# A change to a kernel

A Trainium2 kernel in raw Bass. Each change is traced through the code before it is run; then its result is given, and at the end why.

## The inputs

The reference program's inputs, by name, type and shape:

~~~text
x: float32 [6250, 128]
src: int32 [206250]
dst: int32 [206250]
edge_weight: float32 [206250]
L0_gnn_W: float32 [128, 128]
L0_gnn_W_gate: float32 [128, 1]
L0_gnn_b_gate: float32 [1]
L1_gnn_W: float32 [128, 128]
L1_gnn_b: float32 [128]
L2_gnn_W_msg: float32 [256, 128]
L2_gnn_b_msg: float32 [128]
L2_gnn_W_upd: float32 [256, 128]
L2_gnn_b_upd: float32 [128]
L3_gnn_hyperedge_weight: float32 [6250]
L3_gnn_W: float32 [128, 128]
L3_gnn_b: float32 [128]
L3_gnn_gamma: float32 [128]
L3_gnn_beta: float32 [128]
~~~

## The kernel

This version passes the check below. Parts that the changes do not touch are left out, as marked.

~~~python
from contextlib import ExitStack
import concourse.bass as bass
import numpy as np
from concourse import mybir
from concourse.bass import IndirectOffsetOnAxis
F32, I32, BF16, F16 = mybir.dt.float32, mybir.dt.int32, mybir.dt.bfloat16, mybir.dt.float16
ALU = mybir.AluOpType
ACT = mybir.ActivationFunctionType
AX = mybir.AxisListType
P = 128
NODES, EDGES = 6250, 206250
TILES = -(-NODES // P)
LAST = NODES - (TILES - 1) * P
WD = 2
WCOLS = WD * TILES
GROUPS = 25
WINDOWS = GROUPS * P
HOT = 8
# ... lines 19 to 25 stand in the diff
ROWS = P * SAMPLES
PADDED = ROWS * ALIGN + P
NO_NODE = 16384
FITS = P // ALIGN - 1
LOW = 2048.0
WIDE = P + 2
# ... lines 32 to 40 stand in the diff
        return t[:, j]
    return t[:, bass.ds(j, 1)].rearrange("p a f -> p (a f)")
def slab(t, j):
    if isinstance(j, int):
        return t[j]
    return t[bass.ds(j, 1)].rearrange("a p n -> (a p) n")
def on(j, lag=0):
# ... lines 48 to 57 stand in the diff
        body(j, 0, j)
    with eng.Fori(0, (TILES - peel) // SLOTS) as k:
        for u in range(SLOTS):
# ... lines 61 to 74 stand in the diff
    def __call__(self, ins):
        self.n += 1
        ins.then_inc(self.sem, 1)
        self.eng.wait_ge(self.sem, self.start + self.n)
def gnn_kernel(nc, x, src, dst, edge_weight, w0, wg0, bg0, w1, b1, wm, bm, wu, bu, hyper, w3, b3, gamma, beta, out):
    ctx = ExitStack()
    with ctx:
        sems = {}
        def s(name):
            if name not in sems:
                sems[name] = ctx.enter_context(nc.semaphore(name))
            return sems[name]
        place = [16512]
        def at(name, shape, dt, offset):
            size = int(np.prod(shape[1:])) * ESIZE[dt]
            return nc.alloc_sbuf_tensor_at(name, shape, dt, offset=offset), offset + -(-size // 32) * 32
        def keep(name, shape, dt):
            t, place[0] = at(name, shape, dt, place[0])
            return t
        src_pad = nc.dram_tensor("src_pad", (PADDED,), I32).ap()
# ... lines 95 to 105 stand in the diff
        w_h = keep("w_h", [P, 2, P], F32)
        w_s = keep("w_s", [P, P], F32)
        b1s = keep("b1s", [P, P], F32)
        bus = keep("bus", [P, P], F32)
        bmu = keep("bmu", [P, P], F32)
        cols = keep("cols", [P, 8], F32)
# ... lines 112 to 117 left out
        binv = keep("binv", [P, TILES], F32)
        hyp = keep("hyp", [P, TILES], F32)
        t49 = keep("t49", [P, 3, TILES], F32)
        small = keep("small", [P, SLOTS, 8], F32)
# ... lines 122 to 151 stand in the diff
        diff, o = at("diff", [P, P], I32, o)
# ... lines 153 to 159 stand in the diff
        hs0, o = at("hs0", [P, SLOTS, P], F32, o)
        hts0, o = at("hts0", [P, SLOTS, P], F32, o)
        assert o <= nc.sbuf_usable_end, o
# ... lines 163 to 169 stand in the diff
        hrow, o = at("hrow", [P, SLOTS, P], F32, o)
        upd, o = at("upd", [P, SLOTS, 2, P], F32, o)
        hbig, o2 = at("hbig", [P, 2, SET, P], F32, o)
        dbig, _ = at("dbig", [P, 2, SET, P], F32, o2)
# ... lines 174 to 182 left out
        shift, g = at("shift", [P, TILES], F32, g)
        one_hot, g = at("one_hot", [P, P], F32, g)
        dinv, g = at("dinv", [P, TILES], F32, g)
# ... lines 186 to 192 stand in the diff
            return bass.AP(ap.tensor, 0, [[0, P], [1, n]])
# ... lines 194 to 207 stand in the diff
                sp.dma_start(b[0:EDGES].rearrange("(a b) -> a b", a=15), a.rearrange("(a b) -> a b", a=15)).then_inc(s("pad_in"), 16)
            sp.wait_ge(s("pads"), 2)
            for k, b in ((1, dst_pad), (0, src_pad), (0, w_pad)):
                sp.dma_start(vec(b[EDGES:PADDED]), pad_rows[0:1, k, :]).then_inc(s("pad_in"), 16)
            sp.dma_start(X[:, 0:TILES - 1, :], x[0:(TILES - 1) * P].rearrange("(i p) f -> p i f", p=P)).then_inc(s("x_in"), 16)
            sp.wait_ge(s("x_zero"), 1)
            sp.dma_start(X[0:LAST, TILES - 1, :], x[(TILES - 1) * P:NODES]).then_inc(s("x_in"), 16)
            for to, of in ((w0g[:, 0:P], w0), (w0g[:, P:P + 1], wg0), (w3s[:], w3), (w_h[:, 0], wu[0:P]),
# ... lines 216 to 218 left out
                           (cols[:, 2:3], gamma.rearrange("(a b) -> a b", b=1)), (cols[:, 3:4], beta.rearrange("(a b) -> a b", b=1))):
                sp.dma_start(to, of).then_inc(s("weights_in"), 16)
            sp.wait_ge(s("x_zero"), 2)
            sp.dma_start(hrows[0:TILES - 1, :], hyper[0:(TILES - 1) * P].rearrange("(i p) -> i p", p=P)).then_inc(s("weights_in"), 16)
# ... lines 223 to 228 stand in the diff
                if general:
# ... lines 230 to 257 stand in the diff
                sp.dma_start(h_dram.rearrange("(i p) f -> p i f", p=P), rows_all[:]).then_inc(s("g_table"), 16)
                with sp.Fori(0, CHUNKS) as c:
                    sp.wait_ge(s("g_free"), c + (ph * (CHUNKS + 1) + 1))
                    for a, b in enumerate((src_pad, dst_pad, w_pad)):
                        sp.dma_start(edge_in[:, a:a + 1], b[bass.ds(c * P, P)].rearrange("(a b) -> a b", b=1)).then_inc(s("g_in"), 16)
# ... lines 263 to 272 stand in the diff
            g.memset(pad_rows[0:1, 0, :], 0).then_inc(s("pads"), 1)
            g.memset(pad_rows[0:1, 1, :], NO_NODE).then_inc(s("pads"), 1)
            g.memset(X[:, TILES - 1, :], 0.0).then_inc(s("x_zero"), 1)
            g.memset(hrows[:], 0.0).then_inc(s("x_zero"), 1)
            g.iota(diff[:], pattern=[[1, P]], base=0, channel_multiplier=-1).then_inc(s("iotas"), 1)
# ... lines 278 to 289 stand in the diff
                pool.wait_ge(s("meta"), GROUPS // 5)
                g.iota(gio[:], pattern=[[1, P]], base=0, channel_multiplier=0, allow_small_or_imprecise_dtypes=True)
                g.iota(shift[:], pattern=[[-P, TILES]], base=0, channel_multiplier=0, allow_small_or_imprecise_dtypes=True).then_inc(s("g_iotas"), 1)
# ... lines 293 to 301 left out
        def _(pe):
            mm, tr = nc.tensor.matmul, nc.tensor.transpose
# ... lines 304 to 308 left out
            tr(ps[:, 0, 2 * P:3 * P], wraw[:, 2], ident[:]).then_inc(s("w_ps"), 1)
# ... lines 310 to 312 left out
            mm(ps[:, 1, 2 * P:3 * P], wraw[:, 6], wraw[:, 3], start=True, stop=True).then_inc(s("w_ps"), 1)
            pe.wait_ge(s("hot_samples"), 1)
            for f in range(SAMPLES):
                last = mm(ps[:, 2, 0:GROUPS], hot_b[:, f, :], hot_g[:, f, :], start=f == 0, stop=f == SAMPLES - 1)
            last.then_inc(s("hist_ps"), 1)
            pe.wait_ge(s("hist"), 1)
# ... lines 319 to 325 stand in the diff
                    if later(j, 2):
                        pe.wait_ge(s("h0_copied"), j - 1)
                    tr(ps[:, 4 + c % 2, 0:P], hs0[:, c % SLOTS], ident[:]).then_inc(s("h0_turned"), 1)
                if on(j, 1):
                    t, d = j - 1, c - 1
                    pe.wait_ge(s("h0_copied"), t + 1)
                    if later(t, 2):
                        pe.wait_ge(s("h0_done"), t - 1)
                    mm(ps[:, 6 + d % 2, 0:P + 1], hts0[:, d % SLOTS], w0g[:], start=True, stop=True).then_inc(s("h0_mm"), 1)
            tiles_loop(pe, first_step, 1)
            with pe.Fori(0, GROUPS // 5) as k:
                for u in range(5):
                    n = k * 5 + u
                    pe.wait_ge(s("pre"), n + 1)
                    for a in range(3):
                        last = tr(ps[:, u, a * P:(a + 1) * P], pre[:, u, a], ident[:])
                    last.then_inc(s("turned"), 1)
            def general_sum(ph):
                with pe.Fori(0, CHUNKS) as c:
                    with pe.Fori(0, TILES) as j:
# ... lines 346 to 411 stand in the diff
                            pe.wait_ge(s(f"agg_ready{ph}"), t + 1)
                            if later(t, 2):
                                pe.wait_ge(s(f"aggt_ready{ph}"), t - 1)
# ... lines 415 to 417 left out
                            tr(ps[:, 4 + d % 2, 0:P], agg[:, d % SLOTS], ident[:]).then_inc(s(f"t_done{ph}"), 1)
                        if ph != 3 and on(j, 2):
# ... lines 420 to 424 left out
                            if ph == 1:
                                last = mm(o[:, 0:P], aggt[:, d % SLOTS, 0], w1t[:], start=True, stop=True)
                            elif ph == 2:
                                mm(o[:, 0:P], aggt[:, d % SLOTS, 0], w_s[:], start=True, stop=True)
                                last = mm(o[:, 0:2 * P], aggt[:, d % SLOTS, 1], w_h[:].rearrange("p a f -> p (a f)"), start=False, stop=True, skip_group_check=True)
                            else:
                                last = mm(o[:, 0:P], w3s[:], aggt[:, d % SLOTS, 0], start=True, stop=True)
                            last.then_inc(s(f"mm_done{ph}"), 1)
                    if general:
                        general_sum(ph)
                    else:
                        pe.wait_ge(s(f"h_ready{ph}"), SET if ph < 4 else TILES)
# ... lines 437 to 439 left out
            def last_step(j, k, c):
                if on(j):
# ... lines 442 to 444 left out
                    tr(ps[:, 4 + c % 2, 0:P], hrow[:, c % SLOTS], ident[:]).then_inc(s("y_turned"), 1)
            tiles_loop(pe, last_step, 0)
        @block.vector
        def _(dve):
# ... lines 449 to 455 stand in the diff
            dve.wait_ge(s("consts"), 1)
            dve.wait_ge(s("weights_in"), 16 * 17)
            v.tensor_scalar(wraw[:, 6], ones[:], cols[:, 0:1], None, ALU.mult)
# ... lines 459 to 466 left out
            ch = Chain(dve, s("dve"))
# ... lines 468 to 471 left out
            ch(v.tensor_scalar(smp[:, 1], runs, 8, None, ALU.logical_shift_right))
            ch(v.tensor_copy(smpf[:], smp[:]))
            v.tensor_tensor(hot_g[:], io_b[:, 0:GROUPS].unsqueeze(1).to_broadcast([P, SAMPLES, GROUPS]),
                            smpf[:, 1].unsqueeze(2).to_broadcast([P, SAMPLES, GROUPS]), ALU.is_equal)
# ... lines 476 to 493 stand in the diff
                c = Chain(dve, s(f"norm{ph}"))
                half = lambda a: stats[:, :, a]
                v.tensor_tensor(t49[:, 0], half(1), half(4), ALU.add)
                v.tensor_tensor(t49[:, 1], half(1), half(4), ALU.subtract)
# ... lines 498 to 500 left out
                v.scalar_tensor_tensor(t49[:, 1], t49[:, 1], 0.25, t49[:, 2], ALU.mult, ALU.add).then_inc(s(f"var{ph}"), 1)
                dve.wait_ge(s(f"std{ph}"), 1)
                c(v.reciprocal(rstd[:], t49[:, 1]))
                v.scalar_tensor_tensor(nmr[:], t49[:, 0], -0.5, rstd[:], ALU.mult, ALU.mult).then_inc(s(f"normed{ph}"), 1)
            dve.wait_ge(s("x_in"), 32)
            for j in range(TILES):
                last = v.bn_stats(stats[:, j], X[:, j])
            last.then_inc(s("stats0"), 1)
# ... lines 509 to 518 left out
            dve.wait_ge(s("h0_done"), TILES)
            with dve.Fori(0, GROUPS // 5) as k:
                for u in range(5):
# ... lines 522 to 527 left out
                    v.tensor_copy(pre[:, u, 2], field(2).bitcast(F32))
                    c(v.scalar_tensor_tensor(pre[:, u, 1], field(1), float(TILES), ri[:, u, 1], ALU.mult, ALU.add))
                    c(v.tensor_scalar(pre[:, u, 1], pre[:, u, 1], basef[:, bass.ds(n, 1)], -1.0, ALU.add, ALU.max))
# ... lines 531 to 548 stand in the diff
                c(v.tensor_copy(indeg[:], extra[:, :, 0]))
                v.tensor_scalar(t49[:, 0], indeg[:], 1.0, None, ALU.max)
                c(v.tensor_scalar(t49[:, 1], indeg[:], 0.0, None, ALU.is_gt))
                c(v.reciprocal(t49[:, 2], t49[:, 0]))
                c(v.tensor_tensor(binv[:], t49[:, 2], t49[:, 1], ALU.mult))
            def general_sum(ph):
                to, of = (0, 1) if ph in (0, 4) else (1, 0)
                v.memset(acc[:], 0.0).then_inc(s("g_free"), 1)
                dve.wait_ge(s("g_free"), ph * (CHUNKS + 1) + 1)
                with dve.Fori(0, CHUNKS) as n:
                    c = Chain(dve, s("g_chain"), (n + ph * CHUNKS) * 2)
                    dve.wait_ge(s("g_in"), (n + (ph * CHUNKS + 1)) * 48)
# ... lines 561 to 565 left out
                    v.tensor_scalar(pick[:], edge_in[:, of:of + 1], float(NODES - 1), None, ALU.min).then_inc(s("g_pick"), 1)
# ... lines 567 to 569 left out
                    with dve.Fori(0, TILES) as j:
                        v.tensor_scalar(one_hot[:], gio[:], keys[:, bass.ds(j + 2, 1)], keys[:, 1:2], ALU.is_equal, ALU.mult).then_inc(s("g_hot"), 1)
                        dve.wait_ge(s("g_mm"), (n + ph * CHUNKS) * TILES + j + 1)
                        v.tensor_tensor(row(acc, j), row(acc, j), ps[:, 0, 0:WIDE], ALU.add).then_inc(s("g_add"), 1)
                        dve.wait_ge(s("g_add"), (n + ph * CHUNKS) * TILES + j + 1)
            def layers(general):
                def hots(j, h):
                    b = h % 2
                    hot = j * TILE_HOTS + h
                    if not (isinstance(j, int) and j == 0 and h < 2):
# ... lines 580 to 586 stand in the diff
                                    meta_w[:, pairs].unsqueeze(3).to_broadcast([P, PAIRS, WEIGHTS, WCOLS, 2]), ALU.mult).then_inc(s("hot_ready"), 1)
                def add_four(t, b, g):
                    n, e = t * FOURS + g, (b + g) % 2
                    lo, hi = 4 * g, min(4 * g + 4, TILES)
                    dve.wait_ge(s("four_done"), n + 1)
# ... lines 592 to 602 stand in the diff
                if general:
                    dve.wait_ge(s("g_iotas"), 1)
                    v.memset(rows_all[:], 0.0).then_inc(s("g_zero"), 1)
                    dve.wait_ge(s("g_zero"), 1)
                    v.tensor_copy(rows_all[:, :, 0:P], H0[:]).then_inc(s("g_rows_all"), 1)
                    general_sum(0)
# ... lines 609 to 620 stand in the diff
                def split(ph):
                    if ph == 1:
                        counts_stored(dve)
                    for c in range(SET):
                        dve.wait_ge(s(f"split_h{ph}"), c + 1)
                        to = Ha[:, c * SET:(c + 1) * SET, 0:P]
                        v.tensor_copy(to, hbig[:, c % 2]).then_inc(s(f"split_hi{ph}"), 1)
# ... lines 628 to 630 left out
                        v.tensor_tensor(dbig[:, c % 2], hbig[:, c % 2], to, ALU.subtract).then_inc(s(f"split_d{ph}"), 1)
                for ph in (1, 2, 3, 4):
# ... lines 633 to 663 left out
                    def step(j, k, c, ph=ph):
# ... lines 665 to 674 left out
                        if on(j) and not general:
# ... lines 676 to 681 left out
                            elif ph == 3:
# ... lines 683 to 687 left out
                                hi = Hb[:, j, 0:P] if isinstance(j, int) else Hb[:, bass.ds(j, 1), 0:P].rearrange("p a f -> p (a f)")
# ... lines 689 to 730 left out
            flat = OT[:].rearrange("p i n -> p (i n)")
            lots = [(a, min(a + 512, NODES)) for a in range(0, NODES, 512)]
            for n, (a, z) in enumerate(lots):
                last = v.bn_stats(stats[:, n], flat[:, a:z])
# ... lines 735 to 749 left out
        def _(act):
# ... lines 751 to 759 left out
            def first_step(j, k, c):
# ... lines 761 to 764 left out
                if on(j, 2):
# ... lines 766 to 768 left out
                    a.activation(small[:, d % SLOTS, 0:1], o[:, P:P + 1], ACT.Sigmoid, bias=cols[:, 4:5]).then_inc(s("gated"), 1)
                    act.wait_ge(s("gated"), t + 1)
# ... lines 771 to 801 stand in the diff
                        if general:
                            with act.Fori(0, TILES) as i:
                                to = rows_all[:, bass.ds(i, 1), 0:P].rearrange("p a f -> p (a f)")
                                relu_row(to, i).then_inc(s("g_h"), 1)
                    if ph < 4 and not general:
                        if ph == 1:
                            counts_stored(act)
                        for c in range(SET + 1):
                            if c < SET:
                                if c >= 2:
                                    act.wait_ge(s(f"split_d{ph}"), c - 1)
                                for i in range(SET):
                                    last = relu_row(hbig[:, c % 2, i], c * SET + i)
                                last.then_inc(s(f"split_h{ph}"), 1)
                            if c:
                                act.wait_ge(s(f"split_d{ph}"), c)
                                a.activation(Ha[:, (c - 1) * SET:c * SET, P:2 * P], dbig[:, (c - 1) % 2], ACT.Copy, scale=LOW).then_inc(s(f"h_ready{ph}"), 1)
                    def step(j, k, c, ph=ph):
# ... lines 820 to 838 left out
                        if ph == 3 and on(j, 1):
                            t, d = j - 1, c - 1
                            act.wait_ge(s("e_rest"), t + 1)
                            lo = Hb[:, t, P:2 * P] if isinstance(t, int) else Hb[:, bass.ds(t, 1), P:2 * P].rearrange("p a f -> p (a f)")
# ... lines 843 to 875 left out
~~~

## The check

Each version is built for the chip and then run in the instruction-level simulator with its race detector on. The run must end, and the outputs must be finite and agree with the reference within bounds. A version can fail by a data race, a semaphore race, a deadlock, NaN or inf, wrong values, a read of memory that it has not written, or a refusal by the build. The simulator fills memory that was never written with NaN and refuses most reads of bytes that still belong to an earlier tile. The race detector takes semaphore waits and drains, with what follows from them, as order. Queue order serves between TensorE's matmuls and transposes, except in the row-tile case below; on another engine it does not order a compute instruction's write after an earlier compute instruction's read, whatever the distance. It also counts as data races, when nothing orders them, two engines on one PSUM bank and 32-partition quadrant, reads included; two matmuls from different row tiles of one tiling mode into one bank and quadrant; and two Pool instructions in which different Q7 cores both read or both write the same 16 partitions, the cores being counted from each operand's start partition. A wait on an engine's compute instruction covers its earlier compute instructions. Most reads of SBUF or PSUM bytes last written under another tensor's name are refused, padding included.

## Change 1, to the kernel above

~~~diff
--- before.py
+++ after.py
@@ -19,7 +19,7 @@
 TILE_HOTS = P // WD // HOT
 HALF = HOT // 2
 PAIRS = HOT // 2
-WEIGHTS = 3
+WEIGHTS = 2
 ALIGN = 16
 SAMPLES = 101
 RUN = ALIGN * SAMPLES
@@ -32,9 +32,14 @@
 CHUNKS = -(-EDGES // P)
 PARTS = 2 * P + 2
 EPS = 1e-5
-SLOTS = 4
+SLOTS = 6
+W_UP, H_UP = 256.0, 64.0
+W_MAX, W0_MAX = 2.0, 4.0
 SET = 7
 FOURS = -(-TILES // 4)
+HALVES = 2 * TILE_HOTS
+FIRST_HALF = -(-TILES // 2)
+SET_COLS = HALF * WD
 ESIZE = {F32: 4, I32: 4, BF16: 2, F16: 2}
 def row(t, j):
     if isinstance(j, int):
@@ -48,10 +53,10 @@
     return not isinstance(j, int) or 0 <= j - lag < TILES
 def later(j, n):
     return not isinstance(j, int) or j >= n
-def turned_at(h):
+def summed_at(h):
     return range(2 * h, min(2 * h + 2, FOURS))
-def summed_at(h):
-    return turned_at(h - 1) if h else range(0)
+def pair_at(ph, c):
+    return (ph - 1) * FIRST_HALF + c // 2
 def tiles_loop(eng, body, lag):
     peel = SLOTS + 1
     for j in range(peel):
@@ -61,14 +66,10 @@
             body(k * SLOTS + (peel + u), k, peel + u)
     for j in range(TILES, TILES + lag):
         body(j, 0, j)
-def tiles_before(ph, q):
-    return (ph - 1) * len(range(q, TILES, SLOTS))
-def pairs_loop(eng, body):
-    for j in range(3):
-        body(j, j % 2, j // 2)
-    with eng.Fori(0, (TILES - 3) // 2) as k:
-        body(k * 2 + 3, 1, k + 1)
-        body(k * 2 + 4, 0, k + 2)
+def unit_at(c, u):
+    return (c + u) % 3
+def before_at(b, c, u):
+    return (b, c, u - 2) if u >= 2 else (1 - b, c - 1, u + HALVES - 2)
 class Chain:
     def __init__(self, eng, sem, start=0):
         self.eng, self.sem, self.start, self.n = eng, sem, start, 0
@@ -95,11 +96,11 @@
         dst_pad = nc.dram_tensor("dst_pad", (PADDED,), I32).ap()
         w_pad = nc.dram_tensor("w_pad", (PADDED,), I32).ap()
         table = nc.dram_tensor("edge_table", (ROWS, 3 * P), I32).ap()
-        a_dram = nc.dram_tensor("counts", (TILES, P, TILES * P), F16).ap()
-        by_source = nc.dram_tensor("counts_by_source", (TILES, P, TILES * P), F16).ap()
+        by_source = nc.dram_tensor("counts_by_source", (TILES, P, (TILES + 1) * P), F16).ap()
+        g_dram = nc.dram_tensor("gated_parts", (TILES, P, 2 * P), F16).ap()
         X = keep("X", [P, TILES, P], F32)
         ident = keep("ident", [P, P], F32)
-        ident16 = keep("ident16", [P, P], F16)
+        minus16 = keep("minus16", [P, P], F16)
         w0g = keep("w0g", [P, P + 1], F32)
         w1t = keep("w1t", [P, P], F32)
         w3s = keep("w3s", [P, P], F32)
@@ -122,30 +123,36 @@
         flag = keep("flag", [P, 1], I32)
         fin = keep("fin", [P, 8], F32)
         base0 = place[0]
-        meta, o = at("meta", [P, 2, WINDOWS // 2, 2], BF16, base0)
-        meta_w, o = at("meta_w", [P, WINDOWS // 2, WEIGHTS, 2], BF16, o)
-        H0, o = at("H0", [P, TILES, P], F32, o)
-        iota_r, o = at("iota_r", [P, P, 2], BF16, o)
-        iota_c, o = at("iota_c", [P, WCOLS, 2], BF16, o)
+        meta, o = at("meta", [P, 2, WINDOWS // 2, 2], F16, base0)
+        meta_w, o = at("meta_w", [P, WINDOWS // 2, WEIGHTS, 2], F16, o)
+        iota_r, o = at("iota_r", [P, P, 2], F16, o)
+        iota_c, o = at("iota_c", [P, TILES, WD, 2], F16, o)
         base1 = o
-        hot_r, o = at("hot_r", [P, 2, PAIRS, P, 2], BF16, o)
-        hot_c, o = at("hot_c", [P, 2, PAIRS, 1 + WEIGHTS, WCOLS, 2], BF16, o)
-        wt, o = at("wt", [P, 2, 4, P], F32, o)
-        stage_w, o = at("stage_w", [P, 2, TILES, P], F32, o)
-        stage_a, o = at("stage_a", [P, 2, TILES, P], F16, o)
+        hot_r, o = at("hot_r", [P, 2, PAIRS, P, 2], F16, o)
+        hot_c, o = at("hot_c", [P, 2, PAIRS, 1 + WEIGHTS, WCOLS, 2], F16, o)
+        stage, o = at("stage", [P, 2, 1 + WEIGHTS, TILES, P], F16, o)
+        wt, o = at("wt", [P, 2, WEIGHTS, TILES, P], F16, o)
+        g_in, o = at("g_in", [P, 2, 2 * P], F16, o)
         assert o <= nc.sbuf_usable_end, o
-        dst_run, o = at("dst_run", [P, RUN + 1], I32, base1)
+        H0, o = at("H0", [P, TILES, P], F32, base1)
+        assert o <= base0 + 60 * 1024
+        dst_run, o = at("dst_run", [P, RUN + 1], I32, o)
+        w_run, o = at("w_run", [P, RUN], I32, o)
+        g_tmp, o = at("g_tmp", [P, SET, P], F32, o)
+        w_lim, o = at("w_lim", [P, 4], F32, o)
         viol, o = at("viol", [P, RUN], BF16, o)
         smp, o = at("smp", [P, 2, SAMPLES], I32, o)
         smpf, o = at("smpf", [P, 2, SAMPLES], BF16, o)
+        G, _ = at("G", [P, TILES, 2, P], F16, o)
         hot_b, o = at("hot_b", [P, SAMPLES, P], BF16, o)
+        assert _ <= o
         hot_g, o = at("hot_g", [P, SAMPLES, GROUPS], BF16, o)
         io_b, o = at("io_b", [P, P], BF16, o)
         before, o = at("before", [P, P], F32, o)
         ones, o = at("ones", [P, P], F32, o)
         hist, o = at("hist", [P, GROUPS], F32, o)
         tot, o = at("tot", [P, 3, GROUPS], F32, o)
-        bad, o = at("bad", [P, 4], F32, o)
+        bad, o = at("bad", [P, 8], F32, o)
         first, o = at("first", [P, GROUPS], I32, o)
         basei, o = at("basei", [P, GROUPS], I32, o)
         basef, o = at("basef", [P, GROUPS], F32, o)
@@ -153,7 +160,6 @@
         rec, o = at("rec", [P, GROUPS, 3 * P], I32, o)
         ri, o = at("ri", [P, 5, 2, P], I32, o)
         pre, o = at("pre", [P, 5, 3, P], F32, o)
-        wres, o = at("wres", [P, 5, 2, P], F32, o)
         pad_rows, o = at("pad_rows", [1, 2, PADDED - EDGES], I32, o)
         wraw, o = at("wraw", [P, 7, P], F32, o)
         hrows, o = at("hrows", [P, P], F32, o)
@@ -163,7 +169,8 @@
         h_dram = nc.dram_tensor("gathered_rows", (TILES * P, WIDE), F32).ap()
         Ha, o = at("Ha", [P, TILES, PARTS], F16, base0)
         Hb, o = at("Hb", [P, TILES, PARTS], F16, o)
-        a_tiles, o = at("a_tiles", [P, SLOTS, TILES, P], F16, o)
+        a_pairs, _ = at("a_pairs", [P, SLOTS // 2, TILES, 2, P], F16, o)
+        a_turned, o = at("a_turned", [P, SLOTS, TILES, P], F16, o)
         low, o = at("low", [P, SLOTS, P], F32, o)
         agg, o = at("agg", [P, SLOTS, P], F32, o)
         aggt, o = at("aggt", [P, SLOTS, 2, P], F32, o)
@@ -186,7 +193,10 @@
         assert g <= nc.sbuf_usable_end, g
         OT, _ = at("OT", [P, TILES, P], F32, base0)
         ps = ctx.enter_context(nc.psum_tensor("ps", [P, 8, 512], F32))
-        ps16 = ps[:].rearrange("p b n -> p (b n)").bitcast(F16).rearrange("p (b n) -> p b n", b=8)
+        def a_slot(ph, c, i):
+            if ph == 4:
+                return a_turned[:, c % SLOTS, i]
+            return a_pairs[:, pair_at(ph, c) % 3, i, c % 2]
         def vec(ap):
             return ap.rearrange("(a b) -> a b", a=1)
         def spread(ap, n):
@@ -194,14 +204,15 @@
         block = ctx.enter_context(nc.Block())
         def branch(eng, layers):
             eng.wait_ge(s("flag"), 1)
-            found = eng.value_load(flag[0:1, 0:1], min_val=0, max_val=2 * P)
+            found = eng.value_load(flag[0:1, 0:1], min_val=0, max_val=8 * P)
             with eng.If(found == 0):
                 layers(False)
             with eng.Else():
                 layers(True)
         def counts_stored(eng):
-            eng.wait_ge(s("a_stored0"), 32 * 25)
-            eng.wait_ge(s("a_stored1"), 32 * 24)
+            eng.wait_ge(s("filled"), 16)
+            eng.wait_ge(s("stored0"), 16 * 25)
+            eng.wait_ge(s("stored1"), 16 * 24)
         @block.sync
         def _(sp):
             for a, b in ((dst, dst_pad), (src, src_pad), (edge_weight.bitcast(I32), w_pad)):
@@ -223,6 +234,7 @@
             sp.dma_start(hrows[TILES - 1:TILES, 0:LAST], vec(hyper[(TILES - 1) * P:NODES])).then_inc(s("weights_in"), 16)
             sp.wait_ge(s("pad_in"), 96)
             sp.dma_start(dst_run[:], bass.AP(dst_pad.tensor, 0, [[RUN, P], [1, RUN + 1]])).then_inc(s("dst_in"), 16)
+            sp.dma_start(w_run[:], bass.AP(w_pad.tensor, 0, [[RUN, P], [1, RUN]])).then_inc(s("w_in"), 16)
             for k, b in enumerate((src_pad, dst_pad, w_pad)):
                 sp.dma_start(table[:, k * P:(k + 1) * P], bass.AP(b.tensor, 0, [[ALIGN, ROWS], [1, P]])).then_inc(s("table_in"), 16)
             def layers(general):
@@ -230,28 +242,44 @@
                     for ph in range(5):
                         general_sum(ph)
                     return
-                def store_counts(j, b):
-                    sp.wait_ge(s("evacuated"), (j + 1) * 16)
-                    sp.dma_start(slab(a_dram, j), stage_a[:, b].rearrange("p i d -> p (i d)")).then_inc(s(f"a_stored{b}"), 16)
+                sp.wait_ge(s("g_parts"), SET)
+                sp.dma_start(g_dram.rearrange("i p n -> p i n"), G[:].rearrange("p i a f -> p i (a f)")).then_inc(s("g_stored"), 16)
+                sp.wait_ge(s("g_stored"), 16)
+                def hand_on(j, k, c):
+                    b = c % 2
+                    if later(j, 2):
+                        sp.wait_ge(s("four_done"), (j - 1) * FOURS)
+                    for a, done in enumerate(("hi_done", "lo_done")):
+                        part = slice(a * P, (a + 1) * P)
+                        sp.wait_ge(s(done), (j + 1) * HALVES)
+                        sp.dma_start(g_in[:, b, part], slab(g_dram, j)[:, part]).then_inc(s(f"g_loaded{b}"), 16)
+                        sp.dma_start_transpose(wt[:, b, a], stage[:, b, 1 + a].rearrange("p i d -> p (i d)")).then_inc(s(f"wt_in{b}"), 16)
                     cols = slice(j * P, (j + 1) * P) if isinstance(j, int) else bass.ds(j * P, P)
-                    sp.dma_start(by_source.rearrange("i p n -> p i n")[:, :, cols], stage_a[:, b]).then_inc(s(f"a_stored{b}"), 16)
-                pairs_loop(sp, lambda j, b, n: store_counts(j, b))
-                sp.wait_ge(s("a_stored0"), 32 * 25)
-                sp.wait_ge(s("a_stored1"), 32 * 24)
+                    sp.dma_start(by_source.rearrange("i p n -> p i n")[:, :, cols], stage[:, b, 0]).then_inc(s(f"stored{b}"), 16)
+                    if isinstance(j, int) and j == 0:
+                        sp.dma_start(by_source.rearrange("i p n -> p i n")[:, :, TILES * P:], stage[:, b, 0]).then_inc(s("filled"), 16)
+                tiles_loop(sp, hand_on, 0)
+                counts_stored(sp)
+                sp.wait_ge(s("added"), FOURS * TILES)
                 for ph in (1, 2, 3, 4):
-                    if ph == 1:
-                        sp.wait_ge(s("added"), FOURS * TILES)
                     def step(j, k, c, ph=ph):
-                        q = c % SLOTS
-                        if on(j):
+                        if not on(j):
+                            return
+                        if ph == 4:
                             if later(j, SLOTS):
-                                sp.wait_ge(s(f"sum_done{ph}"), j - (SLOTS - 1))
+                                sp.wait_ge(s("sum_done4"), j - (SLOTS - 1))
+                            else:
+                                sp.wait_ge(s("sum_done3"), min(TILES, 46 + c // 2 * 2))
+                            sp.dma_start_transpose(a_turned[:, c % SLOTS], slab(by_source, j)[:, 0:TILES * P]).then_inc(s(f"turned_in{c % SLOTS}"), 16)
+                        elif c % 2 == 0:
+                            if later(j, SLOTS):
+                                sp.wait_ge(s(f"sum_done{ph}"), j - (SLOTS - 2))
                             elif ph > 1:
-                                sp.wait_ge(s(f"sum_done{ph - 1}"), TILES)
-                            if ph == 4:
-                                sp.dma_start_transpose(a_tiles[:, q], slab(by_source, j)).then_inc(s(f"a_in{q}"), 16)
-                            else:
-                                sp.dma_start(a_tiles[:, q].rearrange("p i d -> p (i d)"), slab(a_dram, j)).then_inc(s(f"a_in{q}"), 16)
+                                sp.wait_ge(s(f"sum_done{ph - 1}"), min(TILES, 46 + c))
+                            q = pair_at(ph, c) % 3
+                            rows = by_source.rearrange("i p n -> p i n")
+                            cols = slice(j * P, (j + 2) * P) if isinstance(j, int) else bass.ds(j * P, 2 * P)
+                            sp.dma_start(a_pairs[:, q].rearrange("p i a d -> p i (a d)"), rows[:, :, cols]).then_inc(s(f"a_in{q}"), 16)
                     tiles_loop(sp, step, 0)
             def general_sum(ph):
                 sp.wait_ge(s("g_rows_all"), ph + 1)
@@ -263,10 +291,10 @@
             branch(sp, layers)
             for g in range(6):
                 sp.wait_ge(s("x_out"), 8 * (g + 1))
-                sp.dma_start(out[g * 8 * P:(g + 1) * 8 * P].rearrange("(i p) f -> p i f", p=P), X[:, g * 8:(g + 1) * 8, :]).then_inc(s("stored"), 16)
+                sp.dma_start(out[g * 8 * P:(g + 1) * 8 * P].rearrange("(i p) f -> p i f", p=P), X[:, g * 8:(g + 1) * 8, :]).then_inc(s("out_stored"), 16)
             sp.wait_ge(s("x_out"), TILES)
-            sp.dma_start(out[(TILES - 1) * P:NODES], X[0:LAST, TILES - 1, :]).then_inc(s("stored"), 16)
-            sp.wait_ge(s("stored"), 16 * 7)
+            sp.dma_start(out[(TILES - 1) * P:NODES], X[0:LAST, TILES - 1, :]).then_inc(s("out_stored"), 16)
+            sp.wait_ge(s("out_stored"), 16 * 7)
         @block.gpsimd
         def _(pool):
             g = nc.gpsimd
@@ -278,12 +306,22 @@
             g.iota(basei[:], pattern=[[-TILES * WD * P, GROUPS]], base=0, channel_multiplier=-TILES * WD).then_inc(s("iotas"), 1)
             g.iota(io_b[:], pattern=[[1, P]], base=0, channel_multiplier=0, allow_small_or_imprecise_dtypes=True).then_inc(s("iotas"), 1)
             g.iota(iota_r[:], pattern=[[1, P], [0, 2]], base=0, channel_multiplier=0, allow_small_or_imprecise_dtypes=True).then_inc(s("iotas"), 1)
-            g.iota(iota_c[:], pattern=[[1, WCOLS], [0, 2]], base=0, channel_multiplier=0, allow_small_or_imprecise_dtypes=True).then_inc(s("iotas"), 1)
+            g.iota(iota_c[:], pattern=[[1, TILES], [TILES, WD], [0, 2]], base=0, channel_multiplier=0, allow_small_or_imprecise_dtypes=True).then_inc(s("iotas"), 1)
             pool.wait_ge(s("first_ready"), 1)
             pool.wait_ge(s("table_in"), 48)
             for n in range(GROUPS):
                 g.indirect_dma_start(out=rec[:, n, :], out_offset=None, in_=table,
                                      in_offset=IndirectOffsetOnAxis(ap=first[:, n:n + 1], axis=0)).then_inc(s("rec_in"), 16)
+            pool.wait_ge(s("h0_done"), TILES)
+            pool.wait_ge(s("hist_ps"), 1)
+            for c in range(SET):
+                if c:
+                    pool.wait_ge(s("g_parts"), c)
+                g.tensor_scalar(g_tmp[:], H0[:, c * SET:(c + 1) * SET], H_UP, None, ALU.mult).then_inc(s("g_scaled"), 1)
+                pool.wait_ge(s("g_scaled"), c + 1)
+                g.tensor_copy(G[:, c * SET:(c + 1) * SET, 0], g_tmp[:]).then_inc(s("g_high"), 1)
+                pool.wait_ge(s("g_high"), c + 1)
+                g.tensor_tensor(G[:, c * SET:(c + 1) * SET, 1], g_tmp[:], G[:, c * SET:(c + 1) * SET, 0], ALU.subtract).then_inc(s("g_parts"), 1)
             def layers(general):
                 if not general:
                     return
@@ -319,7 +357,7 @@
             mm(ps[:, 3, 0:GROUPS], before[:], hist[:], start=True, stop=True)
             mm(ps[:, 3, 32:32 + GROUPS], ones[:], hist[:], start=True, stop=True).then_inc(s("hist_ps"), 1)
             pe.wait_ge(s("bad"), 1)
-            mm(ps[:, 3, 64:65], ones[:], bad[:, 3:4], start=True, stop=True).then_inc(s("bad_ps"), 1)
+            mm(ps[:, 3, 64:65], ones[:], bad[:, 7:8], start=True, stop=True).then_inc(s("bad_ps"), 1)
             def first_step(j, k, c):
                 if on(j):
                     pe.wait_ge(s("h0_row"), j + 1)
@@ -346,66 +384,73 @@
                         pe.wait_ge(s("g_hot"), (c + ph * CHUNKS) * TILES + j + 1)
                         mm(ps[:, 0, 0:WIDE], one_hot[:], picked[:], start=True, stop=True).then_inc(s("g_mm"), 1)
             def layers(general):
-                def turn_weights(t, b, g):
-                    n, e = t * FOURS + g, (b + g) % 2
-                    if not (isinstance(t, int) and t * FOURS + g < 2):
-                        pe.wait_ge(s("wt_copied"), n - 1)
-                    for i in range(4 * g, min(4 * g + 4, TILES)):
-                        last = tr(ps[:, 4 + e, (i % 4) * P:(i % 4 + 1) * P], stage_w[:, b, i], ident[:])
-                    last.then_inc(s("wt_turned"), 1)
                 def sum_four(t, b, g):
                     n, e = t * FOURS + g, (b + g) % 2
-                    pe.wait_ge(s("wt_copied"), n + 1)
                     if not (isinstance(t, int) and t * FOURS + g < 2):
                         pe.wait_ge(s("added"), n - 1)
                     for i in range(4 * g, min(4 * g + 4, TILES)):
-                        last = mm(ps[:, 6 + e, (i % 4) * P:(i % 4 + 1) * P], wt[:, e, i % 4], row(H0, t), start=True, stop=True)
+                        o = ps[:, 6 + e, (i % 4) * P:(i % 4 + 1) * P]
+                        mm(o, wt[:, b, 0, i], g_in[:, b, 0:P], start=i % 4 == 0, stop=False, skip_group_check=True)
+                        mm(o, wt[:, b, 0, i], g_in[:, b, P:2 * P], start=False, stop=False, skip_group_check=True)
+                        last = mm(o, wt[:, b, 1, i], g_in[:, b, 0:P], start=False, stop=True, skip_group_check=True)
                     last.then_inc(s("four_done"), 1)
-                def build(j, b, behind):
-                    for h in range(TILE_HOTS):
-                        hot = j * TILE_HOTS + h
-                        pe.wait_ge(s("hot_ready"), hot + 1)
-                        for half in range(2):
-                            if not (isinstance(j, int) and j == 0 and h == 0):
-                                pe.wait_ge(s("evacuated"), hot * 2 + half - 1)
-                            for v in range(HALF):
-                                win = half * HALF + v
-                                bank, place_ = half * 2 + v // 2, (v % 2) * WCOLS
-                                both = ps[:, bank, 0:4 * WCOLS].rearrange("p (a n) -> p a n", a=2)[:, :, place_:place_ + WCOLS]
-                                weighted = ps[:, bank, 2 * WCOLS + place_:3 * WCOLS + place_]
-                                rows_ = hot_r[:, h % 2, win // 2, :, win % 2]
-                                codes = lambda a: hot_c[:, h % 2, win // 2, a, :, win % 2]
-                                mm(weighted, rows_, codes(2), start=True, stop=False)
-                                mm(weighted, rows_, codes(3), start=False, stop=True)
-                                last = mm(both, rows_, codes(slice(0, 2)), start=False, stop=True, skip_group_check=True)
-                            last.then_inc(s("unit_done"), 1)
-                        if behind:
-                            if h == 0:
-                                pe.wait_ge(s("evacuated"), j * 16)
-                            behind_step(j - 1, 1 - b, h)
-                def behind_step(t, b, h):
-                    for g in turned_at(h):
-                        turn_weights(t, b, g)
+                def take_high(b, c, u):
+                    o = ps[:, 2 * unit_at(c, u) + 1, 0:HALF * WCOLS].rearrange("p (i x) -> p i x", i=TILES)
+                    mm(o, minus16[:], stage[:, b, 1, :, u * SET_COLS:(u + 1) * SET_COLS], start=False, stop=True, skip_group_check=True).then_inc(s("low_left"), 1)
+                def half_windows(j, b, c, u):
+                    n = j * HALVES + u
+                    if later(j, 1) or u >= 2:
+                        pe.wait_ge(s("hi_done"), n - 1)
+                        take_high(*before_at(b, c, u))
+                    if later(j, 1) or u >= 3:
+                        pe.wait_ge(s("lo_done"), n - 2)
+                    h, bank = (u // 2) % 2, 2 * unit_at(c, u)
+                    for v in range(HALF):
+                        win = (u % 2) * HALF + v
+                        into = lambda k: ps[:, bank + k, 0:HALF * WCOLS].rearrange("p (i x) -> p i x", i=TILES)[:, :, v * WD:(v + 1) * WD]
+                        rows_ = hot_r[:, h, win // 2, :, win % 2]
+                        codes = lambda a: hot_c[:, h, win // 2, a, :, win % 2].rearrange("p (i d) -> p i d", i=TILES)
+                        mm(into(0), rows_, codes(0), start=v == 0, stop=True, skip_group_check=True)
+                        mm(into(1), rows_, codes(1), start=v == 0, stop=False, skip_group_check=True)
+                        last = mm(into(1), rows_, codes(2), start=False, stop=True, skip_group_check=True)
+                    last.then_inc(s("unit_done"), 1)
+                def sums(t, b, n, h):
+                    if h == 0:
+                        pe.wait_ge(s(f"wt_in{b}"), n * 32)
+                        pe.wait_ge(s(f"g_loaded{b}"), n * 32)
                     for g in summed_at(h):
                         sum_four(t, b, g)
+                def build(j, k, c):
+                    for h in range(TILE_HOTS):
+                        pe.wait_ge(s("hot_ready"), j * TILE_HOTS + (h + 1))
+                        half_windows(j, c % 2, c, 2 * h)
+                        half_windows(j, c % 2, c, 2 * h + 1)
+                        if later(j, 2):
+                            sums(j - 2, c % 2, k * (SLOTS // 2) + c // 2, h)
                 if general:
                     general_sum(0)
                 else:
-                    pairs_loop(pe, lambda j, b, n: build(j, b, not isinstance(j, int) or j > 0))
-                    pe.wait_ge(s("evacuated"), TILES * 16)
-                    for h in range(TILE_HOTS):
-                        behind_step(TILES - 1, 0, h)
+                    tiles_loop(pe, build, 0)
+                    for u in (HALVES - 2, HALVES - 1):
+                        pe.wait_ge(s("hi_done"), (TILES - 1) * HALVES + u + 1)
+                        take_high(0, TILES - 1, u)
+                    for t in (TILES - 2, TILES - 1):
+                        for h in range(TILE_HOTS):
+                            sums(t, t % 2, t // 2 + 1, h)
                 for ph in (1, 2, 3, 4):
                     moving = Hb if ph == 4 else Ha
                     def step(j, k, c, ph=ph, moving=moving):
                         q = c % SLOTS
                         if on(j) and not general:
-                            pe.wait_ge(s(f"a_in{q}"), (k + (tiles_before(ph, q) + c // SLOTS + 1)) * 16)
+                            if ph == 4:
+                                pe.wait_ge(s(f"turned_in{q}"), (k + (c // SLOTS + 1)) * 16)
+                            else:
+                                pe.wait_ge(s(f"a_in{pair_at(ph, c) % 3}"), (k + (pair_at(ph, c) // 3 + 1)) * 16)
                             if later(j, 2):
                                 pe.wait_ge(s(f"low_ready{ph}"), j - 1)
                                 pe.wait_ge(s(f"agg_ready{ph}"), j - 1)
                             for i in range(TILES):
-                                last = mm(ps[:, c % 2, 0:PARTS], a_tiles[:, q, i], moving[:, i], start=i == 0, stop=i == TILES - 1)
+                                last = mm(ps[:, c % 2, 0:PARTS], a_slot(ph, c, i), moving[:, i], start=i == 0, stop=i == TILES - 1)
                             last.then_inc(s(f"sum_done{ph}"), 1)
                         if ph != 3 and on(j, 1):
                             t, d = j - 1, c - 1
@@ -449,7 +494,7 @@
             v = nc.vector
             dve.wait_ge(s("iotas"), 5)
             v.tensor_scalar(ident[:], diff[:], 0, None, ALU.is_equal)
-            v.tensor_scalar(ident16[:], diff[:], 0, None, ALU.is_equal)
+            v.tensor_scalar(minus16[:], diff[:], 0, -1.0, ALU.is_equal, ALU.mult)
             v.tensor_scalar(before[:], diff[:], 0, None, ALU.is_gt)
             v.tensor_copy(basef[:], basei[:])
             v.memset(ones[:], 1.0).then_inc(s("consts"), 1)
@@ -476,18 +521,27 @@
             v.tensor_tensor(hot_b[:], io_b[:].unsqueeze(1).to_broadcast([P, SAMPLES, P]),
                             smpf[:, 0].unsqueeze(2).to_broadcast([P, SAMPLES, P]), ALU.is_equal).then_inc(s("hot_samples"), 1)
             v.tensor_reduce(bad[:, 0:1], viol[:], AX.X, ALU.max)
+            dve.wait_ge(s("w_in"), 16)
+            v.tensor_reduce(w_lim[:, 0:1], w_run[:].bitcast(F32), AX.X, ALU.max)
+            v.tensor_reduce(w_lim[:, 1:2], w_run[:].bitcast(F32), AX.X, ALU.min)
+            v.tensor_reduce(w_lim[:, 2:3], w0g[:, 0:P], AX.X, ALU.max)
+            ch(v.tensor_reduce(w_lim[:, 3:4], w0g[:, 0:P], AX.X, ALU.min))
+            v.tensor_scalar(bad[:, 2:3], w_lim[:, 0:1], W_MAX, None, ALU.is_gt)
+            v.tensor_scalar(bad[:, 3:4], w_lim[:, 1:2], -W_MAX, None, ALU.is_lt)
+            v.tensor_scalar(bad[:, 4:5], w_lim[:, 2:3], W0_MAX, None, ALU.is_gt)
+            v.tensor_scalar(bad[:, 5:6], w_lim[:, 3:4], -W0_MAX, None, ALU.is_lt)
             dve.wait_ge(s("hist_ps"), 1)
             v.tensor_copy(hist[:], ps[:, 2, 0:GROUPS]).then_inc(s("hist"), 1)
             dve.wait_ge(s("hist_ps"), 2)
             dve.wait_ge(s("hist"), 1)
-            v.tensor_reduce(bad[:, 1:2], hist[:], AX.X, ALU.max)
+            v.tensor_reduce(bad[:, 6:7], hist[:], AX.X, ALU.max)
             ch(v.tensor_copy(tot[:, 0], ps[:, 3, 32:32 + GROUPS]))
             ch(v.tensor_tensor_scan(tot[:, 1], ones[:, 0:GROUPS], tot[:, 0], 0.0, ALU.mult, ALU.add))
             ch(v.tensor_tensor(tot[:, 2], tot[:, 1], tot[:, 0], ALU.subtract))
             ch(v.tensor_tensor(tot[:, 1], tot[:, 2], ps[:, 3, 0:GROUPS], ALU.add))
             v.tensor_scalar(first[:], tot[:, 1], -1.0, 0.0, ALU.add, ALU.max).then_inc(s("first_ready"), 1)
-            ch(v.tensor_scalar(bad[:, 2:3], bad[:, 1:2], float(FITS), None, ALU.is_gt))
-            v.tensor_tensor(bad[:, 3:4], bad[:, 2:3], bad[:, 0:1], ALU.add).then_inc(s("bad"), 1)
+            ch(v.tensor_scalar(bad[:, 1:2], bad[:, 6:7], float(FITS), None, ALU.is_gt))
+            v.tensor_reduce(bad[:, 7:8], bad[:, 0:6], AX.X, ALU.add).then_inc(s("bad"), 1)
             dve.wait_ge(s("bad_ps"), 1)
             v.tensor_copy(flag[:], ps[:, 3, 64:65]).then_inc(s("flag"), 1)
             def norm(ph):
@@ -531,18 +585,15 @@
                     v.tensor_scalar(pre[:, u, 1], pre[:, u, 1], 255.0, None, ALU.min).then_inc(s("pre"), 1)
                 for u in range(5):
                     n = k * 5 + u
-                    c = Chain(dve, s("dve_meta"), n * 4)
+                    c = Chain(dve, s("dve_meta"), n)
                     pairs = bass.ds(n * (P // 2), P // 2)
                     flat = lambda ap: ap.rearrange("p (n b) -> p n b", b=2)
                     part = lambda a: meta[:, a, pairs] if a < 2 else meta_w[:, pairs, a - 2]
                     dve.wait_ge(s("turned"), n + 1)
                     v.tensor_copy(part(0), flat(ps[:, u, 0:P]))
                     v.tensor_copy(part(1), flat(ps[:, u, P:2 * P]))
-                    c(v.tensor_copy(part(2), flat(ps[:, u, 2 * P:3 * P])))
-                    c(v.tensor_tensor(flat(wres[:, u, 0]), flat(ps[:, u, 2 * P:3 * P]), part(2), ALU.subtract))
-                    c(v.tensor_copy(part(3), flat(wres[:, u, 0])))
-                    c(v.tensor_tensor(flat(wres[:, u, 1]), flat(wres[:, u, 0]), part(3), ALU.subtract))
-                    last = v.tensor_copy(part(4), flat(wres[:, u, 1]))
+                    c(v.tensor_scalar(part(2), flat(ps[:, u, 2 * P:3 * P]), W_UP, None, ALU.mult))
+                    last = v.scalar_tensor_tensor(part(3), flat(ps[:, u, 2 * P:3 * P]), W_UP, part(2), ALU.mult, ALU.subtract)
                 last.then_inc(s("meta"), 1)
             dve.wait_ge(s("meta"), GROUPS // 5)
             def degrees(c):
@@ -580,7 +631,7 @@
                         dve.wait_ge(s("unit_done"), hot * 2 - 2)
                     pairs = bass.ds(hot * PAIRS, PAIRS)
                     key = lambda a, n: meta[:, a, pairs].unsqueeze(2).to_broadcast([P, PAIRS, n, 2])
-                    v.tensor_tensor(hot_c[:, b, :, 0], iota_c[:].unsqueeze(1).to_broadcast([P, PAIRS, WCOLS, 2]), key(1, WCOLS), ALU.is_equal).then_inc(s("hot_codes"), 1)
+                    v.tensor_tensor(hot_c[:, b, :, 0], iota_c[:].rearrange("p i d a -> p (i d) a").unsqueeze(1).to_broadcast([P, PAIRS, WCOLS, 2]), key(1, WCOLS), ALU.is_equal).then_inc(s("hot_codes"), 1)
                     v.tensor_tensor(hot_r[:, b], iota_r[:].unsqueeze(1).to_broadcast([P, PAIRS, P, 2]), key(0, P), ALU.is_equal)
                     dve.wait_ge(s("hot_codes"), hot + 1)
                     v.tensor_tensor(hot_c[:, b, :, 1:1 + WEIGHTS], hot_c[:, b, :, 0].unsqueeze(2).to_broadcast([P, PAIRS, WEIGHTS, WCOLS, 2]),
@@ -592,11 +643,12 @@
                     if not (isinstance(t, int) and t == 0):
                         dve.wait_ge(s("added"), n - (FOURS - 1))
                     xs = X[:, lo:hi].rearrange("p i f -> p (i f)")
-                    v.tensor_tensor(xs, xs, ps[:, 6 + e, 0:(hi - lo) * P], ALU.add).then_inc(s("added"), 1)
-                def build(j, b, n):
+                    v.scalar_tensor_tensor(xs, ps[:, 6 + e, 0:(hi - lo) * P], 1.0 / (W_UP * H_UP), xs, ALU.mult, ALU.add).then_inc(s("added"), 1)
+                def build(j, k, c):
+                    b = c % 2
                     for h in range(TILE_HOTS):
                         hots(j, h)
-                        t, tb, hh = (j - 1, 1 - b, h - 2) if h >= 2 else (j - 2, b, h + TILE_HOTS - 2)
+                        t, tb, hh = (j - 2, b, h - 2) if h >= 2 else (j - 3, 1 - b, h + TILE_HOTS - 2)
                         if not isinstance(t, int) or t >= 0:
                             for g in summed_at(hh):
                                 add_four(t, tb, g)
@@ -609,12 +661,14 @@
                     v.tensor_tensor(X[:], X[:], acc[:, :, 0:P], ALU.add).then_inc(s("g_x"), 1)
                     dve.wait_ge(s("g_x"), 1)
                 else:
-                    pairs_loop(dve, build)
+                    dve.wait_ge(s("g_parts"), SET)
+                    tiles_loop(dve, build, 0)
                     for h in range(TILE_HOTS - 2, TILE_HOTS):
                         for g in summed_at(h):
-                            add_four(TILES - 2, 1, g)
-                    for g in range(FOURS):
-                        add_four(TILES - 1, 0, g)
+                            add_four(TILES - 3, 0, g)
+                    for t in (TILES - 2, TILES - 1):
+                        for g in range(FOURS):
+                            add_four(t, t % 2, g)
                     dve.wait_ge(s("added"), FOURS * TILES)
                 for j in range(TILES):
                     v.bn_stats(stats[:, j], X[:, j])
@@ -771,31 +825,30 @@
                     a.activation(row(H0, t), o[:, 0:P], ACT.Copy, scale=small[:, d % SLOTS, 0:1]).then_inc(s("h0_done"), 1)
             tiles_loop(act, first_step, 2)
             def layers(general):
-                def copy_weights(t, b, h):
-                    for g in turned_at(h):
-                        n, e = t * FOURS + g, (b + g) % 2
-                        act.wait_ge(s("wt_turned"), n + 1)
-                        if not (isinstance(t, int) and t * FOURS + g < 2):
-                            act.wait_ge(s("four_done"), n - 1)
-                        m = min(4, TILES - 4 * g)
-                        a.copy(wt[:, e, 0:m].rearrange("p i d -> p (i d)"), ps[:, 4 + e, 0:m * P]).then_inc(s("wt_copied"), 1)
-                def build(j, b, n):
-                    for u in range(TILE_HOTS * 2):
+                def low_parts(b, c, u):
+                    of = ps[:, 2 * unit_at(c, u) + 1, 0:HALF * WCOLS].rearrange("p (i x) -> p i x", i=TILES)
+                    a.copy(stage[:, b, 2, :, u * SET_COLS:(u + 1) * SET_COLS], of).then_inc(s("lo_done"), 1)
+                def build(j, k, c):
+                    b, n = c % 2, k * (SLOTS // 2) + c // 2
+                    for u in range(HALVES):
+                        if later(j, 1) or u >= 2:
+                            act.wait_ge(s("low_left"), j * HALVES + (u - 1))
+                            low_parts(*before_at(b, c, u))
                         if u == 0 and later(j, 2):
-                            act.wait_ge(s(f"a_stored{b}"), n * 32)
-                            act.wait_ge(s("wt_turned"), (j - 1) * FOURS)
-                        act.wait_ge(s("unit_done"), j * 16 + (u + 1))
-                        for k, stage in ((0, stage_a), (1, stage_w)):
-                            of = ps[:, (u % 2) * 2:(u % 2) * 2 + 2, k * 2 * WCOLS:(k + 1) * 2 * WCOLS].rearrange("p b (d i) -> p i b d", i=TILES)
-                            to = stage[:, b, :, u * 8:(u + 1) * 8].rearrange("p i (b d) -> p i b d", b=2)
-                            last = a.copy(to, of)
-                        last.then_inc(s("evacuated"), 1)
-                        if u % 2 and (not isinstance(j, int) or j):
-                            copy_weights(j - 1, 1 - b, u // 2)
+                            act.wait_ge(s(f"stored{b}"), n * 16)
+                            act.wait_ge(s(f"wt_in{b}"), n * 32)
+                            if isinstance(j, int) and j == 2:
+                                act.wait_ge(s("filled"), 16)
+                        act.wait_ge(s("unit_done"), j * HALVES + (u + 1))
+                        bank = 2 * unit_at(c, u)
+                        of = ps[:, bank:bank + 2, 0:HALF * WCOLS].rearrange("p k (i x) -> p k i x", i=TILES)
+                        a.copy(stage[:, b, 0:2, :, u * SET_COLS:(u + 1) * SET_COLS], of).then_inc(s("hi_done"), 1)
                 if not general:
-                    pairs_loop(act, build)
-                    for h in range(TILE_HOTS):
-                        copy_weights(TILES - 1, 0, h)
+                    act.wait_ge(s("g_stored"), 16)
+                    tiles_loop(act, build, 0)
+                    for u in (HALVES - 2, HALVES - 1):
+                        act.wait_ge(s("low_left"), (TILES - 1) * HALVES + u + 1)
+                        low_parts(0, TILES - 1, u)
                 for ph in (1, 2, 3, 4):
                     if ph < 4:
                         std(ph)
~~~

### Trace

1. Hunks in order.
   - Constants: WEIGHTS 3→2, SLOTS 4→6, HALVES=16, FIRST_HALF=25, SET_COLS=8.
   - Helpers: `pair_at`, `unit_at`, `before_at`; `pairs_loop` goes.
   - DRAM: `by_source` gains one column tile; `g_dram` is new; `a_dram` goes.
   - SBUF: F16 `meta`, `meta_w`, `stage`, `wt`, `g_in`; `H0` moves to base1; `w_run`, `g_tmp`, `w_lim` and `G` (over `hot_b`) are new; `a_pairs` and `a_turned` are aliased.
   - SP: `w_run` load, `hand_on`, pair loads, and ph 4 transposes.
   - Pool: splits H0 into G.
   - PE: `take_high`, `half_windows`, `sums`.
   - DVE: limit checks into `bad`, F16 weights, rescaled `add_four`.
   - ACT: `low_parts` and high evacuation.

2. Loop arithmetic. peel = 7 and (49-7)/6 = 7 trips, so j = 7..48 is covered. j-c = 6k, so c%2, c%3 and c%6 equal those of j. Unit n = 16j+u has n%3 = (j+u)%3 = `unit_at`, because 16%3 = 1. Units therefore rotate through bank pairs 0/1, 2/3, 4/5, and banks 6/7 are left to the sums.

3. Space. From base0, the build set is 26528+4096+9408+75264+50176+1024 = 166496 bytes. The setup set has H0 moved after base1, gains `w_run`, `g_tmp` and 2048 bytes of hs0/hts0, and loses `wres` and a third of `meta_w`; the net growth is about 600 bytes, plus 64 in `small`. H0 ends at base0+51616, below the asserted 61440. `G` needs 25088 bytes and `hot_b` 25856, so `assert _ <= o` holds. The growth is small.

4. Limit checks. `w_run` reads 128*1616 = 206848 of 206976 padded words, after `pad_in` 96. DVE waits `w_in`. The Chain wait after the fourth `w_lim` reduction covers the first three. `bad` columns 0 to 5 are all written, and the last `ch` covers them before the add. At most 6*128 = 768 reaches `flag`, under 1024.

5. Pool split. Can G overwrite `hot_b` while PE reads it? `pool.wait_ge(s("hist_ps"), 1)` follows the histogram's last matmul, so no. `g_tmp` is rewritten only after `g_parts` c. All operands start at partition 0, so cores keep their own partitions. The Trainium skill says consecutive Pool instructions are no barrier; each dependent pair here has a wait anyway.

6. Overlays. `hot_r` and `hot_c` lie on H0; DVE waits `g_parts` 7, after the last read of H0. `stage` covers base0+40032 to 115296, including G; ACT waits `g_stored` 16, and its first write also follows `unit_done`, which follows `hot_ready`, hence all DVE setup reads. `wt` and `g_in` are loaded after `hi_done`, further down that chain. No reader of the older names remains on these paths.

7. Unit pipeline. At n = 2, PE waits `hi_done` 1 and subtracts unit 0's high part in bank 1. At n = 3 it waits `hi_done` 2, takes unit 1, then waits `lo_done` 1 before reusing banks 0/1. ACT at n = 3 waits `low_left` 2, copies unit 1's low part, then waits `unit_done` 4. PE's step 3 needs `lo_done` 1, made at ACT's step 2, whose `low_left` 1 comes from PE's step 2. There is no cycle. Last: PE waits 783 and 784, and ACT waits `low_left` 783 and 784, with b = 0 and c = 48. No bank is held by both engines.

8. Accumulation bits. `into(0)` and `into(1)` start only at v = 0. By the Trainium skill's PSUM page that clears the whole bank's bits, and strided output sets only the addressed columns, so v = 1..3 overwrite first. `codes(2)` and the minus-identity then add. In `sum_four`, `start=i % 4 == 0` clears once per bank, and three products land per column block. Does `take_high` read the right layout? `iota_c` holds i+49d at (i,d), giving column u*8+2v+d, which is what `stage` stores.

9. `hand_on`. At j = 2, SP waits `four_done` 13 (tile 0 summed), then `hi_done` 48 and `lo_done` 48. The last low parts of tile 2 come in ACT's tile 3, u = 0 and 1. ACT at tile 3 waits `stored1` 16 and `wt_in1` 32, from tile 1. PE's tile 3 runs units 0 and 1 before its sums wait on tile 1. Could SP, PE and ACT wait in a ring? Tile 1's hand-off needs no `four_done`, and in general tile j-2's needs sums made in `build(j-2)`; no ring. Counts: j = 8 gives n = 4 (tiles 0, 2, 4, 6); final sums use 24 and 25. One tile per parity is in flight, so increments cannot be confused.

10. Orientation. `wt[d,i,p]` = stage[p,i,d], so `wt` as lhsT with `g_in` gives X rows of tile i. The transposes are F16, 128 partitions, into SBUF, issued from SP only, which the Trainium skill's DMA page allows; it also names SBUF to SBUF transposes.

11. Adds. PE at (j,h) sums g = 2h, 2h+1 of tile j-2; DVE adds them at step h+2. PE's wait `added` n-1 at h needs adds made at DVE step h+1, whose `hots` needs only units of step h-1. After the loop: tile 46 g = 12, then 47 and 48. Parity (b+g)%2 equals (13t+g)%2. The rescale 1/(256*64) undoes W_UP and H_UP. With the weight limits and, if rows are normalised in the omitted lines, |H0|*64 stays near 32768, within F16.

12. Layers. Pair 25 takes slot 1 from pair 22 (tiles 44, 45): `sum_done` 46. c = 2 needs 48 and c = 4 needs 49, matching `min(TILES, 46 + c)`. Later, j = 6 waits 2. PE's `a_in` count is p//3+1. Column tile 49, read with j = 48, is filled under `filled` and awaited. In ph 4, `a_turned` 0/1 lie on pair slot 0 (tiles 44, 45 of ph 3): 46, then 48, then 49. Each `a_turned` slot is fully written before PE reads it. j = 12 waits 3*16 in slot 0, correct.

13. Handover to layers. SP loads `a_pairs` over `stage` and `wt` after `counts_stored` and `added` 637. ACT's last low copy reads bank 1; PE's ph 1 matmul into bank 0/1 first waits `h_ready1`, a later ACT instruction. `hbig` over `wt` is written only after `std(1)` follows DVE's last adds.

14. No printed line yields a fault. The riskiest new access is ACT's reuse of `stage[:, b]` while SP's transposes and store read it; `act.wait_ge(s(f"wt_in{b}"), n * 32)` with the `stored` and `filled` waits closes it. What remains is the builder's acceptance of an SBUF-source transpose and the omitted lines. The forecast is a pass.

Verdict before the run: it passes the check (chance of passing: 80 in 100).

### Result

The version passed the check. It also gave the right result on a Trainium2 chip.

## Why change 1 passed

A near version produced NaN or inf:

~~~text
NonfiniteError: counts_by_source has 802816 nan elements, 50%
~~~

From that version to this one:

~~~diff
--- before.py
+++ after.py
@@ -211,4 +211,5 @@
                 layers(True)
         def counts_stored(eng):
+            eng.wait_ge(s("filled"), 16)
             eng.wait_ge(s("stored0"), 16 * 25)
             eng.wait_ge(s("stored1"), 16 * 24)
@@ -256,4 +257,6 @@
                     cols = slice(j * P, (j + 1) * P) if isinstance(j, int) else bass.ds(j * P, P)
                     sp.dma_start(by_source.rearrange("i p n -> p i n")[:, :, cols], stage[:, b, 0]).then_inc(s(f"stored{b}"), 16)
+                    if isinstance(j, int) and j == 0:
+                        sp.dma_start(by_source.rearrange("i p n -> p i n")[:, :, TILES * P:], stage[:, b, 0]).then_inc(s("filled"), 16)
                 tiles_loop(sp, hand_on, 0)
                 counts_stored(sp)
@@ -835,4 +838,6 @@
                             act.wait_ge(s(f"stored{b}"), n * 16)
                             act.wait_ge(s(f"wt_in{b}"), n * 32)
+                            if isinstance(j, int) and j == 2:
+                                act.wait_ge(s("filled"), 16)
                         act.wait_ge(s("unit_done"), j * HALVES + (u + 1))
                         bank = 2 * unit_at(c, u)
~~~

The pair loads are where it could most easily break. `TILES` is 49, so the last pair load, at j = 48, takes `bass.ds(j * P, 2 * P)`: column tiles 48 and 49. The per-tile stores write only tiles 0 to 48. Tile 49 exists because `by_source` has `(TILES + 1) * P` columns, and only the store to `[:, :, TILES * P:]` at j = 0 writes it, with finite counts of tile 0.

The near version lacks that store. Its message fits exactly: 49 × 128 × 128 = 802816 elements, half of the 1605632 that one pair load reads, hence 50%. The message names the tensor but not the load; the count makes the last pair load the likely one. That unwritten memory holds NaN in the simulator comes from the stated check; the message, which names `counts_by_source` and no output, shows that the read itself is refused for it.

The printed code shows the half is only padding: for j = 48, `a_slot` takes `c % 2` = 0, so PE never multiplies by tile 49. What the chip does without the store is not run.

The other two additions order the new store: `counts_stored` waits `filled` before the loads, and ACT at j = 2 waits `filled` before rewriting `stage[:, 0]`. A version without only those waits is not run.

The trace in hindsight. Step 12 decided it: "Column tile 49, read with j = 48, is filled under `filled` and awaited" is the line the near version lacks. Recounted: 166496 bytes, unit waits 783 and 784, reuse waits 46, 48 and 49, and 13 × 49 = 637 all agree with the code.

Step 14 ranked the reuse of `stage` as riskiest; the near failure was the unwritten tile, closed only briefly in step 12. Step 3 leaves the layers set unsummed, though `SLOTS` 6 enlarges it. Step 11's F16 bound rests on left-out normalisation lines.

The pass settles that the builder accepts the SBUF-source transposes and that space suffices; the right result on the chip settles those transposes there.

To carry over. When a change makes loads take tiles in pairs over an odd tile count, find what the last load's second half reads and who writes those bytes first, even if no instruction uses them. Then check that the filling store is awaited by the load and by the next writer of its source.
